# A change to a kernel

A Trainium2 kernel in raw Bass. Each change is traced through the code before it is run; then its result is given, and at the end why.

## The inputs

The reference program's inputs, by name, type and shape:

~~~text
x: float32 [128, 32, 512]
itok_B_78_3631: int32 [128]
itok_B_0_15: int32 [128]
itok_B_2_6: int32 [128]
L0_cond_log_dt: float32 [32]
L0_cond_C: float32 [32, 64, 2]
L0_cond_log_A_real: float32 [32, 64]
L0_cond_A_imag: float32 [32, 64]
L0_cond_D: float32 [32]
L1_cond_weights: float32 [16, 32, 32]
L2_cond_weights: float32 [16, 32, 32]
L3_cond_W_gate: float32 [1376, 512]
L3_cond_W_up: float32 [1376, 512]
L3_cond_W_down: float32 [512, 1376]
L3_cond_A_gate: float32 [1, 16, 16, 512]
L3_cond_B_gate: float32 [1, 16, 1376, 16]
L3_cond_A_up: float32 [1, 16, 16, 512]
L3_cond_B_up: float32 [1, 16, 1376, 16]
L3_cond_A_down: float32 [1, 16, 16, 1376]
L3_cond_B_down: float32 [1, 16, 512, 16]
~~~

## The kernel

This version passes the check below. Parts that the changes do not touch are left out, as marked.

~~~python
import math
from contextlib import ExitStack
import concourse.bass as bass
from concourse import mybir
ALU = mybir.AluOpType
ACT = mybir.ActivationFunctionType
F32 = mybir.dt.float32
F32R = mybir.dt.float32r
I32 = mybir.dt.int32
SP, ACTE = mybir.EngineType.SP, mybir.EngineType.Activation
B, C, T = 128, 32, 512
NS = 64
NCOND = 16
F = 1376
NA, RANK = 16, 16
P = 128
KT = T // P
FT = -(-F // P)
FTAIL = F - (FT - 1) * P
FP = FT * P
UI, UN = 32, T // 32
GB = P // C
NG = 2
BB = NG * GB
TB = BB * C
NBLK = B // BB
WGU = 2 * KT * FP
WCOLS = WGU + FT * T
NWC = 8
WC = WCOLS // NWC
NWP = 5
BJ = 2
BCH = [list(range(j, min(j + BJ, FT))) for j in range(0, FT, BJ)]
WA, WAD, WB, WBD = RANK * 2 * KT, RANK * FT, FT * 2 * P, T
XJ = (4, 7)
WBDJ = {2: (0, 1, 2), 3: (3, 4, 5), 4: (6, 7)}
AGJ = {5: (0, 1, 2), 6: (3, 4, 5), 7: (6, 7)}
AGSJ = 9
BDJ = 5
CHJ = {2 * c - 2: c for c in range(2, len(BCH))}
MIXJ = 9
ROUND = 12582912.0
PIC = 3.1415925
C1 = 6.28125
C2 = 2.0 * math.pi - C1
K_ID, K_BLK, K_T, K_PU, K_PV, K_S = 0, 128, 384, 896, 912, 944
K_N = 952
UCOLS, VCOLS = C * UN, C * UI
X_SB = UCOLS
X_SBH = UCOLS + C
X_COS = UCOLS + 2 * C
X_CB = X_COS + UCOLS
X_V = X_CB + C
X_N = X_V + VCOLS
def cond_resid_kernel(nc, xT, x, lens, idx, ssm, dskip, cst, w1t, w2, wall, ta, tad, tb, tbd, out):
    kpad = nc.dram_tensor("kpad", (C, P + T), F32, kind="Internal").ap()
    x1p = nc.dram_tensor("x1p", (B * C, T), F32, kind="Internal").ap()
    tm_d = nc.dram_tensor("tm_d", (NCOND, C, 2, C), F32, kind="Internal").ap()
    x1p_bct = x1p.rearrange("(b c) t -> b c t", c=C)
    ctx = ExitStack()
    with ctx:
        def sem(name):
            return ctx.enter_context(nc.semaphore(name))
        def sbin(stack):
            return lambda name, shape, dt=F32: stack.enter_context(nc.sbuf_tensor(name, shape, dt))
        ps = ctx.enter_context(nc.psum_tensor("ps", [P, 8, 512], F32))
        acc = [ps[:, g, :] for g in range(NG)]
        x3p = [ps[:, 2 + g, :] for g in range(NG)]
        wk = [ps[:, 4 + n, :] for n in range(2)]
        la = ps[:, 6, :]
        tdp = ps[:, 7, 0:TB]
        yp = [ps[:, n, :] for n in range(4)]
        kp = [ps[0:UN, 6 + n, :] for n in range(2)]
        wmp = ps[0:C, 5, :]
        def split_buffers(name, shape):
            hi = sbin(ctx)(name + "_hi", shape, F32R)
            with ExitStack() as raw_only:
                raw = sbin(raw_only)(name + "_raw", shape)
            return hi, raw, sbin(ctx)(name + "_lo", shape, F32R)
        sb = sbin(ctx)
        cs = sb("cs", [P, K_N])
        ixs = sb("ixs", [1, 2 * B], I32)
        w_hi, w_raw, w_lo = split_buffers("w", [P, WCOLS])
        wres = [w_hi[:], w_lo[:]]
        conv = ExitStack()
        prep = ExitStack()
        sb = sbin(prep)
        pk = sb("pk", [P, 5, C])
        dsk = sb("dsk", [1, C])
        xs = sb("xs", [P, X_N])
        kk = sb("kk", [P, X_N])
        ex = sb("ex", [P, UCOLS + VCOLS])
        sm = sb("sm", [P, 24, C])
        zer = sb("zer", [C, P])
        kf = sb("kf", [UN, C, UI])
        w1s = sb("w1s", [C, NCOND, C])
        w2s = sb("w2s", [C, NCOND, C])
        wms = sb("wms", [C, NCOND, 2, C])
        prep.close()
        sb = sbin(conv)
        us = [sb("us_hi", [P, 4, KT * B], F32R), sb("us_lo", [P, 4, KT * B], F32R)]
        ts_ = [sb("ts_hi", [P, 4, T], F32R), sb("ts_lo", [P, 4, T], F32R)]
        yo = sb("yo", [P, 4, T])
        ur = sb("ur", [P, 4, KT * B])
        tr = sb("tr", [P, 4, T])
        mk = sb("mk", [P, T])
        leni = sb("leni", [P, 1], I32)
        lenf = sb("lenf", [P, 1])
        conv.close()
        sb = sbin(ctx)
        adg_hi, adg_raw, adg_lo = split_buffers("adg", [P, BB * WAD])
        bg_hi, bg_raw, bg_lo = split_buffers("bg", [P, 2, BJ * 2 * P])
        bdg_hi, bdg_raw, bdg_lo = split_buffers("bdg", [P, WBD])
        x1s = [sb("x1_hi", [P, NG, T], F32R), sb("x1_lo", [P, NG, T], F32R)]
        x3s = [sb("x3_hi", [P, KT, TB], F32R), sb("x3_lo", [P, KT, TB], F32R)]
        tsb = sb("tsb", [P, 2, TB])
        th = [sb("t_hi", [P, 2, TB], F32R), sb("t_lo", [P, 2, TB], F32R)]
        sg = sb("sg", [P, 2, TB])
        ac = [sb("act_hi", [P, 2, TB], F32R), sb("act_lo", [P, 2, TB], F32R)]
        tdm = sb("tdm", [P, TB])
        tdt = [sb("tdt_hi", [P, TB], F32R), sb("tdt_lo", [P, TB], F32R)]
        ag_hi, ag_raw, ag_lo = split_buffers("ag", [P, BB * WA])
        io = sb("io", [P, 2, T])
        wbd = sb("wbd", [P, NG, 2, P], F32R)
        names = """pk cst small lens w12 zer kf kst kout wm wms tst u0 u1 tt0 tt1
            a1 dch ph ex tg kuv kps uhi thi usp0 usp1 usp2 usp3 tsp0 tsp1 tsp2 tsp3 whi wlo y0 y1 y2 y3
            ev0 ev1 ev2 ev3 yst0 yst1 done ag aghi aglo adg adhi adlo b0 b1 bhi blo bdg bdhi bdlo wbd
            xin xsum x1hi x1lo x3mm x3hi x3lo la tm th tl gu silu mul ahi alo down accin
            tdone tdm tdth tdtl accd accA accD ost wz""".split() + [f"wl{n}" for n in range(NWC)]
        s = {n: sem("s_" + n) for n in names}
        def at(eng, value):
            return value if isinstance(value, int) else eng.snap(value)
        wgu = [w[:, 0:WGU].rearrange("p (u k f) -> p u k f", u=2, k=KT) for w in wres]
        wdn = [w[:, WGU:WCOLS].rearrange("p (j t) -> p j t", j=FT) for w in wres]
# ... lines 135 to 137 left out
        def load_toeplitz(eng, h, p):
            src = kpad[bass.ds(h, 2), 0:T] if not isinstance(h, int) else kpad[h:h + 2, 0:T]
            src = bass.AP(src.tensor, src.offset, [[1, P], [P + T, 2], [1, T]])
            eng.dma_start(tr[:, 2 * p:2 * p + 2, :], src).then_inc(s[f"tt{p}"], 16)
        def rows_of(b):
            return b // GB, (b % GB) * C, (b % GB + 1) * C
        def entries(engine, i, which, count):
            row = ixs[0:1, bass.ds((i * 2 + which) * BB, BB)]
            _, values = nc.values_load_multi_w_load_instructions(row, engines=(engine,), min_val=0, max_val=count - 1)
            return [bass.ds(v, 1) for v in values]
        def load_ag(eng, e, batches):
            for b in batches:
                eng.dma_start(ag_raw[:, b * WA:(b + 1) * WA], ta[e[b]].rearrange("a p w -> (a p) w")
                              ).then_inc(s["ag"], 16)
        def load_wbd(eng, e, batches):
            for b in batches:
                g, p0, p1 = rows_of(b)
                eng.dma_start(wbd[p0:p1, g, :, p0:p1].bitcast(F32), tm_d[e[b]].rearrange("a c l d -> (a c) l d")
                              ).then_inc(s["wbd"], 16)
        def w_cols(n):
            return slice(n * WC, (n + 1) * WC)
        block = ctx.enter_context(nc.Block())
        @block.sync
        def _(sp):
            sp.dma_start(pk[:], ssm).then_inc(s["pk"], 16)
            sp.dma_start(cs[:], cst).then_inc(s["cst"], 16)
            sp.dma_start(w1s[:], w1t).then_inc(s["w12"], 16)
            sp.dma_start(w2s[:], w2).then_inc(s["w12"], 16)
            sp.dma_start(dsk[:], dskip).then_inc(s["small"], 16)
            sp.dma_start(leni[:], lens).then_inc(s["lens"], 16)
            sp.dma_start(ixs[:], idx).then_inc(s["small"], 16)
            for p in range(2):
                sp.dma_start(ur[:, 2 * p:2 * p + 2, :], xT[2 * p:2 * p + 2].rearrange("c p w -> p c w")
                             ).then_inc(s[f"u{p}"], 16)
            for n in range(NWC):
                sp.dma_start(w_raw[:, w_cols(n)], wall[:, w_cols(n)]).then_inc(s[f"wl{n}"], 16)
            sp.wait_ge(s["wms"], 2)
            sp.dma_start(tm_d.rearrange("s c l d -> c s l d"), wms[:]).then_inc(s["tst"], 16)
            def conv_io(it, last):
                nxt = [at(sp, it * 4 + 4 + 2 * p) for p in range(2)]
                here = [at(sp, it * 4 + 2 * p) for p in range(2)]
                for p in range(2):
                    if not last:
                        sp.wait_ge(s[f"usp{2 * p}"], it + 1)
                        sp.wait_ge(s[f"usp{2 * p + 1}"], it + 1)
                        sp.dma_start(ur[:, 2 * p:2 * p + 2, :],
                                     xT[bass.ds(nxt[p], 2)].rearrange("c p w -> p c w")).then_inc(s[f"u{p}"], 16)
                        sp.wait_ge(s[f"tsp{2 * p}"], it + 1)
                        sp.wait_ge(s[f"tsp{2 * p + 1}"], it + 1)
                        load_toeplitz(sp, nxt[p], p)
                    sp.wait_ge(s[f"ev{2 * p}"], it + 1)
                    sp.wait_ge(s[f"ev{2 * p + 1}"], it + 1)
                    sp.dma_start(x1p_bct[:, bass.ds(here[p], 2), :], yo[:, 2 * p:2 * p + 2, :]
                                 ).then_inc(s[f"yst{p}"], 16)
            with sp.Fori(0, C // 4 - 1) as it:
                conv_io(it, False)
            sp.wait_ge(s["wz"], 1)
            sp.wait_ge(s["tst"], 16)
            load_wbd(sp, entries(SP, 0, 1, NCOND), range(BB))
            load_ag(sp, entries(SP, 0, 0, NA), range(BB))
            sp.dma_start(io[:, 1, :], x[0:P, :]).then_inc(s["xin"], 16)
            conv_io(C // 4 - 1, True)
            sp.wait_ge(s["yst0"], 16 * C // 4)
            sp.wait_ge(s["yst1"], 16 * C // 4)
            sp.dma_start(io[:, 0, :], x1p[0:P, :]).then_inc(s["xin"], 16)
            sp.wait_ge(s["done"], 3)
            def load_adg(e, free):
                if free is not None:
                    sp.wait_ge(*free)
                for b in range(BB):
                    sp.dma_start(adg_raw[:, b * WAD:(b + 1) * WAD], tad[e[b]].rearrange("a p w -> (a p) w")
                                 ).then_inc(s["adg"], 16)
            def load_b(e, c, free):
                if free is not None:
                    sp.wait_ge(*free)
                o, w = BCH[c][0] * 2 * P, len(BCH[c]) * 2 * P
                for b in range(BB):
                    sp.dma_start(bg_raw[b * RANK:(b + 1) * RANK, c % 2, 0:w],
                                 tb[e[b], :, o:o + w].rearrange("a k w -> (a k) w")).then_inc(s[f"b{c % 2}"], 16)
            def load_bdg(e, free):
                if free is not None:
                    sp.wait_ge(*free)
                for b in range(BB):
                    sp.dma_start(bdg_raw[b * RANK:(b + 1) * RANK, :], tbd[e[b]].rearrange("a k w -> (a k) w")).then_inc(s["bdg"], 16)
            def load_x(i, g, stored=None):
                first = at(sp, i * TB + g * P)
                if stored is not None:
                    sp.wait_ge(s["ost"], stored)
                if g > 0:
                    sp.wait_ge(s["x1lo"], i * NG + g)
                sp.dma_start(io[:, 0, :], x1p[bass.ds(first, P), :]).then_inc(s["xin"], 16)
                sp.dma_start(io[:, 1, :], x[bass.ds(first, P), :]).then_inc(s["xin"], 16)
            e0 = entries(SP, 0, 0, NA)
            sp.sem_inc(s["ost"], 16)
            load_b(e0, 0, None)
            load_x(0, 1)
            load_b(e0, 1, None)
            load_adg(e0, None)
            load_bdg(e0, None)
            def block_io(i, last):
                here = entries(SP, i, 0, NA)
                for c in range(2, len(BCH) + 2):
                    free = (s["gu"], i * FT + BCH[c - 2][-1] + 1)
                    if c < len(BCH):
                        load_b(here, c, free)
                    elif not last:
                        load_b(ahead, c - len(BCH), free)
                    if c == 2 and not last:
                        load_x(i + 1, 0, i * 16 * NG + 16)
                    if c == 3 and not last:
                        ahead = entries(SP, i + 1, 0, NA)
                    if c == 4 and not last:
                        load_x(i + 1, 1)
                if not last:
                    load_adg(ahead, (s["tdone"], i + 1))
                    load_bdg(ahead, (s["accd"], i + 1))
                first = [at(sp, i * TB + g * P) for g in range(NG)]
                for g, name in enumerate(("accA", "accD")):
                    sp.wait_ge(s[name], i + 2)
                    sp.dma_start(out[bass.ds(first[g], P), :], io[:, g, :]).then_inc(s["ost"], 16)
            with sp.Fori(0, NBLK - 1) as i:
                block_io(i, False)
            block_io(NBLK - 1, True)
            sp.wait_ge(s["ost"], 16 * NG * NBLK + 16)
        @block.gpsimd
        def _(pool):
            nc.gpsimd.memset(zer[:], 0.0).then_inc(s["zer"], 1)
            nc.gpsimd.memset(wbd[:].bitcast(F32), 0.0).then_inc(s["wz"], 1)
            for n in range(NWP):
                pool.wait_ge(s["whi"], n + 1)
                nc.gpsimd.tensor_tensor(w_lo[:, w_cols(n)], w_raw[:, w_cols(n)],
                                        w_hi[:, w_cols(n)].bitcast(F32), ALU.subtract).then_inc(s["wlo"], 1)
            def lows(it):
                for k in range(4):
                    if k % 2 == 0:
                        pool.wait_ge(s["uhi"], it * 4 + k + 1)
                        nc.gpsimd.tensor_tensor(us[1][:, k, :], ur[:, k, :], us[0][:, k, :].bitcast(F32),
                                                ALU.subtract).then_inc(s[f"usp{k}"], 1)
                    pool.wait_ge(s["thi"], it * 4 + k + 1)
                    nc.gpsimd.tensor_tensor(ts_[1][:, k, :], tr[:, k, :], ts_[0][:, k, :].bitcast(F32),
                                            ALU.subtract).then_inc(s[f"tsp{k}"], 1)
            with pool.Fori(0, C // 4) as it:
                lows(it)
            for k in range(4):
                pool.wait_ge(s[f"tsp{k}"], C // 4)
            pool.wait_ge(s["usp0"], C // 4)
            pool.wait_ge(s["usp2"], C // 4)
            pool.wait_ge(s["yst0"], 16 * C // 4)
            pool.wait_ge(s["yst1"], 16 * C // 4)
            pool.sem_inc(s["done"], 1)
            pool.wait_ge(s["done"], 3)
            def block_sum(i, g):
                pool.wait_ge(s["xin"], (i * NG + g + 1) * 32)
                nc.gpsimd.tensor_tensor(io[:, 0, :], io[:, 0, :], io[:, 1, :], ALU.add).then_inc(s["xsum"], 1)
                pool.wait_ge(s["x1hi"], i * NG + g + 1)
                nc.gpsimd.tensor_tensor(x1s[1][:, g, :], io[:, 0, :], x1s[0][:, g, :].bitcast(F32),
                                        ALU.subtract).then_inc(s["x1lo"], 1)
            def ag_low(i):
                pool.wait_ge(s["aghi"], i + 1)
                nc.gpsimd.tensor_tensor(ag_lo[:], ag_raw[:], ag_hi[:].bitcast(F32), ALU.subtract
                                        ).then_inc(s["aglo"], 1)
            def bdg_low(i):
                pool.wait_ge(s["bdhi"], i + 1)
                nc.gpsimd.tensor_tensor(bdg_lo[:], bdg_raw[:], bdg_hi[:].bitcast(F32), ALU.subtract
                                        ).then_inc(s["bdlo"], 1)
            block_sum(0, 0)
            block_sum(0, 1)
            ag_low(0)
            def lows3(i, last):
                for j in range(FT):
                    m = P if j < FT - 1 else FTAIL
                    pool.wait_ge(s["ahi"], i * FT + j + 1)
                    nc.gpsimd.tensor_tensor(ac[1][0:m, j % 2, :], sg[0:m, j % 2, :], ac[0][0:m, j % 2, :].bitcast(F32),
                                            ALU.subtract).then_inc(s["alo"], 1)
                    if j in XJ and not last:
                        block_sum(i + 1, XJ.index(j))
                    if j == BDJ:
                        bdg_low(i)
                    if j == AGSJ and not last:
                        ag_low(i + 1)
            with pool.Fori(0, NBLK - 1) as i:
                lows3(i, False)
            lows3(NBLK - 1, True)
        @block.scalar
        def _(act):
            def w_high(chunks):
                for n in chunks:
                    act.wait_ge(s[f"wl{n}"], 16)
                    nc.scalar.activation(w_hi[:, w_cols(n)], w_raw[:, w_cols(n)], ACT.Copy).then_inc(s["whi"], 1)
            act.wait_ge(s["pk"], 16)
            nc.scalar.activation(sm[:, 0, :], pk[:, 4, :], ACT.Exp).then_inc(s["a1"], 1)
            nc.scalar.activation(sm[:, 1, :], pk[:, 0, :], ACT.Exp).then_inc(s["a1"], 1)
            act.wait_ge(s["ex"], 1)
            nc.scalar.activation(sm[:, 4, :], sm[:, 2, :], ACT.Tanh, scale=0.5).then_inc(s["a1"], 1)
            nc.scalar.activation(ex[:], ex[:], ACT.Exp).then_inc(s["a1"], 1)
            w_high(range(0, NWC // 2))
            act.wait_ge(s["ph"], 1)
            for lo, hi, off in ((0, X_COS, None), (X_COS, X_V, K_S + 4), (X_V, X_N, K_S + 3)):
                last = nc.scalar.activation(xs[:, lo:hi], xs[:, lo:hi], ACT.Sin,
                                            **({} if off is None else {"bias": cs[:, off:off + 1]}))
            last.then_inc(s["tg"], 1)
            act.wait_ge(s["wm"], 1)
            wm3 = wmp.rearrange("c (s d) -> c s d", d=C)
            nc.scalar.activation(wms[:, :, 0, :].bitcast(F32R), wm3, ACT.Copy).then_inc(s["wms"], 1)
            w_high(range(NWC // 2, NWC))
            act.wait_ge(s["zer"], 1)
            act.dma_start(kpad[:, 0:P - 1], zer[:, 0:P - 1]).then_inc(s["kout"], 16)
            act.wait_ge(s["kf"], 1)
            act.dma_start(kpad[:, P - 1:P - 1 + T].rearrange("h (i j) -> i h j", j=UI), kf[:]).then_inc(s["kout"], 16)
            act.wait_ge(s["kout"], 32)
            for p in range(2):
                load_toeplitz(act, 2 * p, p)
            def highs(it, first):
                for k in range(4):
                    act.wait_ge(s[f"u{k // 2}"], it * 16 + 16)
                    if not first:
                        act.wait_ge(s[f"y{k}"], it)
                    nc.scalar.activation(us[0][:, k, :], ur[:, k, :], ACT.Copy).then_inc(s["uhi"], 1)
                    act.wait_ge(s[f"tt{k // 2}"], it * 16 + 16)
                    nc.scalar.activation(ts_[0][:, k, :], tr[:, k, :], ACT.Copy).then_inc(s["thi"], 1)
            act.wait_ge(s["tst"], 16)
            highs(0, True)
            with act.Fori(1, C // 4) as it:
                highs(it, False)
            for k in range(4):
                act.wait_ge(s[f"y{k}"], C // 4)
            act.sem_inc(s["done"], 1)
            act.wait_ge(s["done"], 3)
            act.sem_inc(s["accA"], 1)
            def x1_hi(i, groups):
                for g in groups:
                    act.wait_ge(s["xsum"], i * NG + g + 1)
                    nc.scalar.activation(x1s[0][:, g, :], io[:, 0, :], ACT.Copy).then_inc(s["x1hi"], 1)
            def ag_hi_(i):
                act.wait_ge(s["ag"], (i + 1) * 16 * BB)
                nc.scalar.activation(ag_hi[:], ag_raw[:], ACT.Copy).then_inc(s["aghi"], 1)
            def adg_hi_(i):
                act.wait_ge(s["adg"], (i + 1) * 16 * BB)
                nc.scalar.activation(adg_hi[:], adg_raw[:], ACT.Copy).then_inc(s["adhi"], 1)
            def bdg_hi_(i):
                act.wait_ge(s["bdg"], (i + 1) * 16 * BB)
                nc.scalar.activation(bdg_hi[:], bdg_raw[:], ACT.Copy).then_inc(s["bdhi"], 1)
            def b_hi(i, c):
                w = len(BCH[c]) * 2 * P
                act.wait_ge(s[f"b{c % 2}"], (i * (len(BCH) // 2) + c // 2 + 1) * 16 * BB)
                nc.scalar.activation(bg_hi[:, c % 2, 0:w], bg_raw[:, c % 2, 0:w], ACT.Copy).then_inc(s["bhi"], 1)
            def x3_hi(i):
                for g in range(NG):
                    act.wait_ge(s["x3mm"], i * NG + g + 1)
                    nc.scalar.activation(x3s[0][:, :, g * P:(g + 1) * P],
                                         x3p[g].rearrange("p (k n) -> p k n", k=KT), ACT.Copy).then_inc(s["x3hi"], 1)
            def t_hi(i):
                act.wait_ge(s["tm"], i + 1)
                nc.scalar.activation(th[0][:], tsb[:], ACT.Copy).then_inc(s["th"], 1)
            def act_tile(i, j):
                m = P if j < FT - 1 else FTAIL
                act.wait_ge(s["gu"], i * FT + j + 1)
                nc.scalar.activation(sg[0:m, j % 2, :], wk[j % 2][0:m, 0:TB], ACT.Silu).then_inc(s["silu"], 1)
                act.wait_ge(s["mul"], i * FT + j + 1)
                nc.scalar.activation(ac[0][0:m, j % 2, :], sg[0:m, j % 2, :], ACT.Copy).then_inc(s["ahi"], 1)
            x1_hi(0, range(NG))
            ag_hi_(0)
            b_hi(0, 0)
            x3_hi(0)
            t_hi(0)
            act_tile(0, 0)
            b_hi(0, 1)
            adg_hi_(0)
            def act_block(i, last):
                for j in range(1, FT):
                    act_tile(i, j)
                    if j in CHJ:
                        b_hi(i, CHJ[j])
                    if j == BDJ:
                        bdg_hi_(i)
                    if last:
                        continue
                    if j == 2:
                        conds, adapters = entries(ACTE, i + 1, 1, NCOND), entries(ACTE, i + 1, 0, NA)
                        act.wait_ge(s["accin"], i + 1)
                    if j in WBDJ:
                        load_wbd(act, conds, WBDJ[j])
                    if j in AGJ:
                        load_ag(act, adapters, AGJ[j])
                    if j in XJ:
                        x1_hi(i + 1, (XJ.index(j),))
                    if j == AGSJ:
                        ag_hi_(i + 1)
                if not last:
                    x3_hi(i + 1)
                    b_hi(i + 1, 0)
                    t_hi(i + 1)
                act.wait_ge(s["tdm"], i + 1)
                nc.scalar.activation(tdt[0][:], tdm[:], ACT.Copy).then_inc(s["tdth"], 1)
                if not last:
                    act_tile(i + 1, 0)
                    b_hi(i + 1, 1)
                    adg_hi_(i + 1)
                act.wait_ge(s["accd"], i + 1)
                nc.scalar.activation(io[:, 0, :], acc[0], ACT.Copy).then_inc(s["accA"], 1)
            with act.Fori(0, NBLK - 1) as i:
                act_block(i, False)
            act_block(NBLK - 1, True)
        @block.vector
        def _(dve):
            chain = [0]
            def link(ins):
                chain[0] += 1
                ins.then_inc(s["dch"], 1)
                dve.wait_ge(s["dch"], chain[0])
            V = nc.vector
            dve.wait_ge(s["a1"], 2)
            dve.wait_ge(s["cst"], 16)
            def v(n):
                return sm[:, n, :]
            DT, EA, A_, BI, TH = 0, 1, 2, 3, 4
# ... lines 454 to 458 left out
            def outer(dst, col, powers, n):
                return V.tensor_tensor(dst.rearrange("p (h n) -> p h n", n=n),
                                       v(col).unsqueeze(2).to_broadcast([P, C, n]),
                                       powers.unsqueeze(1).to_broadcast([P, C, n]), ALU.mult)
# ... lines 463 to 468 left out
            V.tensor_copy(xs[:, X_CB:X_CB + C], v(BI))
            link(V.tensor_scalar(xs[:, X_SBH:X_SBH + C], v(BI), 0.5, None, ALU.mult))
            i2p = 1.0 / (2.0 * math.pi)
            col = [cs[:, K_S + n:K_S + n + 1] for n in range(8)]
# ... lines 473 to 525 left out
            link(V.tensor_tensor(uc3, xs[:, X_COS:X_COS + UCOLS].rearrange("p (h n) -> p h n", n=UN),
                                 v(PP).unsqueeze(2).to_broadcast([P, C, UN]), ALU.mult))
            link(V.tensor_tensor(kk[:, 0:UCOLS], kk[:, UCOLS:2 * UCOLS], kk[:, 0:UCOLS], ALU.subtract))
            V.tensor_tensor(kk[:, 0:UCOLS], kk[:, 0:UCOLS], ex[:, 0:UCOLS], ALU.mult)
            V.tensor_tensor(xs[:, X_V:X_N], xs[:, X_V:X_N], ex[:, UCOLS:], ALU.mult).then_inc(s["kuv"], 1)
            dve.wait_ge(s["wms"], 1)
            V.tensor_tensor(wms[:, :, 1, :].bitcast(F32R), wmp.rearrange("c (s d) -> c s d", d=C),
                            wms[:, :, 0, :], ALU.subtract).then_inc(s["wms"], 1)
            dve.wait_ge(s["kps"], 1)
            for n in range(2):
                last = V.tensor_scalar(kf[:].rearrange("i h j -> i (h j)")[:, n * 512:(n + 1) * 512], kp[n], 2.0,
                                       None, ALU.mult)
            link(last)
            dve.wait_ge(s["small"], 32)
            d0 = kf[0:1, :, 0:1].rearrange("i h j -> i (h j)")
            V.tensor_tensor(d0, d0, dsk[:], ALU.add).then_inc(s["kf"], 1)
            dve.wait_ge(s["lens"], 16)
            link(V.tensor_copy(lenf[:], leni[:]))
            link(V.tensor_scalar(mk[:], tvals, lenf[:, 0:1], None, ALU.is_lt))
            def w_low(chunks):
                for n in chunks:
                    dve.wait_ge(s["whi"], n + 1)
                    V.tensor_tensor(w_lo[:, w_cols(n)], w_raw[:, w_cols(n)],
                                    w_hi[:, w_cols(n)].bitcast(F32), ALU.subtract).then_inc(s["wlo"], 1)
            def evac(it, first):
                def u_low(k):
                    dve.wait_ge(s["uhi"], it * 4 + k + 1)
                    V.tensor_tensor(us[1][:, k, :], ur[:, k, :], us[0][:, k, :].bitcast(F32),
                                    ALU.subtract).then_inc(s[f"usp{k}"], 1)
                def out_of_psum(k):
                    dve.wait_ge(s[f"y{k}"], it + 1)
                    if not first:
                        dve.wait_ge(s[f"yst{k // 2}"], it * 16)
                    V.tensor_tensor(yo[:, k, :], yp[k], mk[:], ALU.mult).then_inc(s[f"ev{k}"], 1)
                u_low(1)
                out_of_psum(0)
                u_low(3)
                out_of_psum(1)
                if first:
                    w_low(range(NWP, NWC))
                out_of_psum(2)
                out_of_psum(3)
            evac(0, True)
            with dve.Fori(1, C // 4) as it:
                evac(it, False)
            dve.wait_ge(s["ev3"], C // 4)
            dve.wait_ge(s["usp1"], C // 4)
            dve.wait_ge(s["usp3"], C // 4)
            dve.sem_inc(s["done"], 1)
            dve.wait_ge(s["done"], 3)
            dve.sem_inc(s["accD"], 1)
            def x3_lo(i):
                for g in range(NG):
                    dve.wait_ge(s["x3hi"], i * NG + g + 1)
                    V.tensor_tensor(x3s[1][:, :, g * P:(g + 1) * P], x3p[g].rearrange("p (k n) -> p k n", k=KT),
                                    x3s[0][:, :, g * P:(g + 1) * P].bitcast(F32), ALU.subtract
                                    ).then_inc(s["x3lo"], 1)
            def t_mask(i):
                dve.wait_ge(s["la"], i + 1)
                V.tensor_tensor(tsb[:], la.rearrange("p (u n) -> p u n", u=2),
                                blk.unsqueeze(1).to_broadcast([P, 2, TB]), ALU.mult).then_inc(s["tm"], 1)
            def t_low(i):
                dve.wait_ge(s["th"], i + 1)
                V.tensor_tensor(th[1][:], tsb[:], th[0][:].bitcast(F32), ALU.subtract).then_inc(s["tl"], 1)
            def b_low(i, c):
                w = len(BCH[c]) * 2 * P
                dve.wait_ge(s["bhi"], i * len(BCH) + c + 1)
                V.tensor_tensor(bg_lo[:, c % 2, 0:w], bg_raw[:, c % 2, 0:w],
                                bg_hi[:, c % 2, 0:w].bitcast(F32), ALU.subtract).then_inc(s["blo"], 1)
            def adg_low(i):
                dve.wait_ge(s["adhi"], i + 1)
                V.tensor_tensor(adg_lo[:], adg_raw[:], adg_hi[:].bitcast(F32), ALU.subtract
                                ).then_inc(s["adlo"], 1)
            def act_mul(i, j):
                m = P if j < FT - 1 else FTAIL
                dve.wait_ge(s["silu"], i * FT + j + 1)
                V.tensor_tensor(sg[0:m, j % 2, :], sg[0:m, j % 2, :], wk[j % 2][0:m, TB:2 * TB], ALU.mult
                                ).then_inc(s["mul"], 1)
# ... lines 604 to 608 left out
            b_low(0, 1)
            adg_low(0)
            def dve_block(i, last):
                for j in range(1, FT):
                    act_mul(i, j)
                    if j in CHJ:
                        b_low(i, CHJ[j])
                if not last:
                    x3_lo(i + 1)
                    b_low(i + 1, 0)
                dve.wait_ge(s["tdone"], i + 1)
                V.tensor_tensor(tdm[:], tdp, blk, ALU.mult).then_inc(s["tdm"], 1)
                if not last:
                    t_mask(i + 1)
                    t_low(i + 1)
                dve.wait_ge(s["tdth"], i + 1)
                V.tensor_tensor(tdt[1][:], tdm[:], tdt[0][:].bitcast(F32), ALU.subtract).then_inc(s["tdtl"], 1)
                if not last:
                    act_mul(i + 1, 0)
                    b_low(i + 1, 1)
                    adg_low(i + 1)
                dve.wait_ge(s["accd"], i + 1)
                V.tensor_copy(io[:, 1, :], acc[1]).then_inc(s["accD"], 1)
            with dve.Fori(0, NBLK - 1) as i:
                dve_block(i, False)
            dve_block(NBLK - 1, True)
        @block.tensor
        def _(pe):
            mm = nc.tensor.matmul
            pe.wait_ge(s["kst"], 1)
            for c in range(NCOND):
                last = mm(wmp[:, c * C:(c + 1) * C], w1s[:, c, :], w2s[:, c, :], start=True, stop=True)
            last.then_inc(s["wm"], 1)
            pe.wait_ge(s["kuv"], 1)
            for h in range(C):
                n, o = h // (C // 2), h % (C // 2) * UI
                last = mm(kp[n][:, o:o + UI], kk[:, h * UN:(h + 1) * UN],
                          xs[:, X_V + h * UI:X_V + (h + 1) * UI], start=True, stop=True)
            last.then_inc(s["kps"], 1)
            PASSES = ((0, 0), (0, 1), (1, 0))
            def conv_block(it, first):
                for k in range(4):
                    pe.wait_ge(s[f"usp{k}"], it + 1)
                    pe.wait_ge(s[f"tsp{k}"], it + 1)
                    if not first:
                        pe.wait_ge(s[f"ev{k}"], it)
                    for c in range(KT):
                        for a, b in PASSES:
                            last = mm(yp[k][:, c * P:T], us[a][:, k, c * P:(c + 1) * P], ts_[b][:, k, 0:T - c * P],
                                      start=(c == 0 and a + b == 0), stop=(c == KT - 1 and a == 1))
                    last.then_inc(s[f"y{k}"], 1)
            conv_block(0, True)
            with pe.Fori(1, C // 4) as it:
                conv_block(it, False)
            pe.wait_ge(s["wlo"], NWC)
            def mix_transposed(i):
                for g in range(NG):
                    for k in range(KT):
                        for a, b in PASSES:
                            last = mm(x3p[g][:, k * P:(k + 1) * P], x1s[a][:, g, k * P:(k + 1) * P],
                                      wbd[:, g, b, :], start=(a + b == 0), stop=(a == 1))
                    last.then_inc(s["x3mm"], 1)
            def lora_a(i):
                for u in range(2):
                    for k in range(KT):
                        for a, b in PASSES:
                            w = (ag_hi[:], ag_lo[:])[a].rearrange("p (n w) -> p n w", w=2 * KT)[:, :, u * KT + k]
                            last = mm(la[:, u * TB:(u + 1) * TB], w, x3s[b][:, k, :],
                                      start=(u == 0 and k == 0 and a + b == 0), stop=(k == KT - 1 and a == 1),
                                      skip_group_check=True)
                last.then_inc(s["la"], 1)
            def gate_up(i, j):
# ... lines 681 to 690 left out
                if j % BJ == 0:
                    pe.wait_ge(s["blo"], i * len(BCH) + c + 1)
                for u in range(2):
                    for a, b in PASSES:
                        o = (j % BJ * 2 + u) * P
                        rows = (bg_hi[:, c % 2, o:o + m], bg_lo[:, c % 2, o:o + m])[a]
                        last = mm(out_[u], rows, th[b][:, u, :],
                                  start=False, stop=(u == 1 and a == 1), skip_group_check=True)
                last.then_inc(s["gu"], 1)
            def start_acc(i):
                for g in range(NG):
                    for n, (a, b) in enumerate(PASSES):
                        last = mm(acc[g], wbd[:, g, a, :], x1s[b][:, g, :], start=(n == 0), stop=False,
                                  skip_group_check=True)
                last.then_inc(s["accin"], 1)
            def down(i, j):
# ... lines 707 to 710 left out
                def project(a, b):
                    for g in range(NG):
                        mm(acc[g], act_[a][:, g * P:(g + 1) * P], wdn[b][0:m, j, :], start=False, stop=False,
                           skip_group_check=True)
# ... lines 715 to 720 left out
                for a, b in PASSES:
                    last = mm(tdp, adv[a], act_[b], start=(j == 0 and a + b == 0),
                              stop=(j == FT - 1 and a == 1), skip_group_check=True)
                last.then_inc(s["tdone" if j == FT - 1 else "down"], 1)
            def lora_b_down(i):
                for g in range(NG):
                    for a, b in PASSES:
                        rows = (bdg_hi[:], bdg_lo[:])[b]
                        last = mm(acc[g], tdt[a][:, g * P:(g + 1) * P], rows, start=False, stop=(a == 1),
                                  skip_group_check=True)
                last.then_inc(s["accd"], 1)
            def next_mix(i):
                pe.wait_ge(s["x1lo"], i * NG + NG)
                pe.wait_ge(s["wbd"], (i + 1) * 16 * BB)
                mix_transposed(i)
            next_mix(0)
            pe.wait_ge(s["x3lo"], NG)
            pe.wait_ge(s["aglo"], 1)
            lora_a(0)
            gate_up(0, 0)
            def pe_block(i, last):
# ... lines 742 to 755 left out
                if not last:
                    pe.wait_ge(s["x3lo"], i * NG + 2 * NG)
                    pe.wait_ge(s["aglo"], i + 2)
                    lora_a(i + 1)
# ... lines 760 to 768 left out
def kernel(**inputs):
# ... lines 770 to 776 left out
    def twice(a):
        return np.concatenate([a.T, a.T], axis=0)
# ... lines 779 to 793 left out
    def hidden(w):
        o = np.zeros((P, KT, FP), np.float32)
        o[:, :, :F] = w.T.reshape(KT, P, F).transpose(1, 0, 2)
        return o.reshape(P, KT * FP)
# ... lines 798 to 820 left out
    for name, a in arrays.items():
        a = np.ascontiguousarray(a)
        feeds["in_" + name] = a
        args.append(nc.dram_tensor("in_" + name, a.shape, mb.dt.from_np(a.dtype), kind="ExternalInput").ap())
    args.append(nc.dram_tensor("out_x", (B * C, T), mb.dt.from_np(np.dtype("float32")), kind="ExternalOutput").ap())
# ... lines 826 to 829 left out
~~~

## The check

Each version is built for the chip and then run in the instruction-level simulator with its race detector on. The run must end, and the outputs must be finite and agree with the reference within bounds. A version can fail by a data race, a semaphore race, a deadlock, NaN or inf, wrong values, a read of memory that it has not written, or a refusal by the build. The simulator fills memory that was never written with NaN and refuses most reads of bytes that still belong to an earlier tile.

## Change 1, to the kernel above

~~~diff
--- before.py
+++ after.py
@@ -28,16 +28,17 @@
 WCOLS = WGU + FT * T
 NWC = 8
 WC = WCOLS // NWC
+NW0 = 2
 NWP = 5
 BJ = 2
 BCH = [list(range(j, min(j + BJ, FT))) for j in range(0, FT, BJ)]
 WA, WAD, WB, WBD = RANK * 2 * KT, RANK * FT, FT * 2 * P, T
 XJ = (4, 7)
-WBDJ = {2: (0, 1, 2), 3: (3, 4, 5), 4: (6, 7)}
-AGJ = {5: (0, 1, 2), 6: (3, 4, 5), 7: (6, 7)}
+WBDJ = {2: (0, 1), 3: (2, 3), 4: (4, 5), 5: (6, 7)}
+AGJ = {6: (0, 1, 2), 7: (3, 4, 5), 8: (6, 7)}
 AGSJ = 9
 BDJ = 5
-CHJ = {2 * c - 2: c for c in range(2, len(BCH))}
+CHJ = {2 * c - 1: c for c in range(2, len(BCH))}
 MIXJ = 9
 ROUND = 12582912.0
 PIC = 3.1415925
@@ -80,6 +81,8 @@
         sb = sbin(ctx)
         cs = sb("cs", [P, K_N])
         ixs = sb("ixs", [1, 2 * B], I32)
+        leni = sb("leni", [P, 1], I32)
+        lenf = sb("lenf", [P, 1])
         w_hi, w_raw, w_lo = split_buffers("w", [P, WCOLS])
         wres = [w_hi[:], w_lo[:]]
         conv = ExitStack()
@@ -104,8 +107,6 @@
         ur = sb("ur", [P, 4, KT * B])
         tr = sb("tr", [P, 4, T])
         mk = sb("mk", [P, T])
-        leni = sb("leni", [P, 1], I32)
-        lenf = sb("lenf", [P, 1])
         conv.close()
         sb = sbin(ctx)
         adg_hi, adg_raw, adg_lo = split_buffers("adg", [P, BB * WAD])
@@ -171,8 +172,15 @@
                              ).then_inc(s[f"u{p}"], 16)
             for n in range(NWC):
                 sp.dma_start(w_raw[:, w_cols(n)], wall[:, w_cols(n)]).then_inc(s[f"wl{n}"], 16)
+            sp.wait_ge(s["small"], 32)
+            load_ag(sp, entries(SP, 0, 0, NA), range(BB))
+            sp.dma_start(io[:, 1, :], x[0:P, :]).then_inc(s["xin"], 16)
             sp.wait_ge(s["wms"], 2)
             sp.dma_start(tm_d.rearrange("s c l d -> c s l d"), wms[:]).then_inc(s["tst"], 16)
+            first_mixes = entries(SP, 0, 1, NCOND)
+            sp.wait_ge(s["wz"], 1)
+            sp.wait_ge(s["tst"], 16)
+            load_wbd(sp, first_mixes, range(BB))
             def conv_io(it, last):
                 nxt = [at(sp, it * 4 + 4 + 2 * p) for p in range(2)]
                 here = [at(sp, it * 4 + 2 * p) for p in range(2)]
@@ -191,11 +199,6 @@
                                  ).then_inc(s[f"yst{p}"], 16)
             with sp.Fori(0, C // 4 - 1) as it:
                 conv_io(it, False)
-            sp.wait_ge(s["wz"], 1)
-            sp.wait_ge(s["tst"], 16)
-            load_wbd(sp, entries(SP, 0, 1, NCOND), range(BB))
-            load_ag(sp, entries(SP, 0, 0, NA), range(BB))
-            sp.dma_start(io[:, 1, :], x[0:P, :]).then_inc(s["xin"], 16)
             conv_io(C // 4 - 1, True)
             sp.wait_ge(s["yst0"], 16 * C // 4)
             sp.wait_ge(s["yst1"], 16 * C // 4)
@@ -227,38 +230,31 @@
                     sp.wait_ge(s["x1lo"], i * NG + g)
                 sp.dma_start(io[:, 0, :], x1p[bass.ds(first, P), :]).then_inc(s["xin"], 16)
                 sp.dma_start(io[:, 1, :], x[bass.ds(first, P), :]).then_inc(s["xin"], 16)
-            e0 = entries(SP, 0, 0, NA)
-            sp.sem_inc(s["ost"], 16)
-            load_b(e0, 0, None)
-            load_x(0, 1)
-            load_b(e0, 1, None)
-            load_adg(e0, None)
-            load_bdg(e0, None)
-            def block_io(i, last):
-                here = entries(SP, i, 0, NA)
-                for c in range(2, len(BCH) + 2):
-                    free = (s["gu"], i * FT + BCH[c - 2][-1] + 1)
-                    if c < len(BCH):
-                        load_b(here, c, free)
-                    elif not last:
-                        load_b(ahead, c - len(BCH), free)
-                    if c == 2 and not last:
-                        load_x(i + 1, 0, i * 16 * NG + 16)
-                    if c == 3 and not last:
-                        ahead = entries(SP, i + 1, 0, NA)
-                    if c == 4 and not last:
-                        load_x(i + 1, 1)
-                if not last:
-                    load_adg(ahead, (s["tdone"], i + 1))
-                    load_bdg(ahead, (s["accd"], i + 1))
+            def store_out(i):
                 first = [at(sp, i * TB + g * P) for g in range(NG)]
                 for g, name in enumerate(("accA", "accD")):
                     sp.wait_ge(s[name], i + 2)
                     sp.dma_start(out[bass.ds(first[g], P), :], io[:, g, :]).then_inc(s["ost"], 16)
-            with sp.Fori(0, NBLK - 1) as i:
-                block_io(i, False)
-            block_io(NBLK - 1, True)
-            sp.wait_ge(s["ost"], 16 * NG * NBLK + 16)
+            def block_io(i, first, last):
+                e = entries(SP, i, 0, NA)
+                if first:
+                    load_x(0, 1)
+                load_b(e, 0, None if first else (s["gu"], (i - 1) * FT + BCH[-2][-1] + 1))
+                load_b(e, 1, None if first else (s["gu"], i * FT))
+                load_adg(e, None if first else (s["tdone"], i))
+                load_bdg(e, None if first else (s["accd"], i))
+                if not first:
+                    store_out(i - 1)
+                for c in range(2, len(BCH)):
+                    load_b(e, c, (s["gu"], i * FT + BCH[c - 2][-1] + 1))
+                    if c < 4 and not last:
+                        load_x(i + 1, c - 2, i * 16 * NG if c == 2 and not first else None)
+            block_io(0, True, False)
+            with sp.Fori(1, NBLK - 1) as i:
+                block_io(i, False, False)
+            block_io(NBLK - 1, False, True)
+            store_out(NBLK - 1)
+            sp.wait_ge(s["ost"], 16 * NG * NBLK)
         @block.gpsimd
         def _(pool):
             nc.gpsimd.memset(zer[:], 0.0).then_inc(s["zer"], 1)
@@ -269,10 +265,6 @@
                                         w_hi[:, w_cols(n)].bitcast(F32), ALU.subtract).then_inc(s["wlo"], 1)
             def lows(it):
                 for k in range(4):
-                    if k % 2 == 0:
-                        pool.wait_ge(s["uhi"], it * 4 + k + 1)
-                        nc.gpsimd.tensor_tensor(us[1][:, k, :], ur[:, k, :], us[0][:, k, :].bitcast(F32),
-                                                ALU.subtract).then_inc(s[f"usp{k}"], 1)
                     pool.wait_ge(s["thi"], it * 4 + k + 1)
                     nc.gpsimd.tensor_tensor(ts_[1][:, k, :], tr[:, k, :], ts_[0][:, k, :].bitcast(F32),
                                             ALU.subtract).then_inc(s[f"tsp{k}"], 1)
@@ -280,8 +272,6 @@
                 lows(it)
             for k in range(4):
                 pool.wait_ge(s[f"tsp{k}"], C // 4)
-            pool.wait_ge(s["usp0"], C // 4)
-            pool.wait_ge(s["usp2"], C // 4)
             pool.wait_ge(s["yst0"], 16 * C // 4)
             pool.wait_ge(s["yst1"], 16 * C // 4)
             pool.sem_inc(s["done"], 1)
@@ -330,7 +320,7 @@
             act.wait_ge(s["ex"], 1)
             nc.scalar.activation(sm[:, 4, :], sm[:, 2, :], ACT.Tanh, scale=0.5).then_inc(s["a1"], 1)
             nc.scalar.activation(ex[:], ex[:], ACT.Exp).then_inc(s["a1"], 1)
-            w_high(range(0, NWC // 2))
+            w_high(range(0, NW0))
             act.wait_ge(s["ph"], 1)
             for lo, hi, off in ((0, X_COS, None), (X_COS, X_V, K_S + 4), (X_V, X_N, K_S + 3)):
                 last = nc.scalar.activation(xs[:, lo:hi], xs[:, lo:hi], ACT.Sin,
@@ -339,7 +329,7 @@
             act.wait_ge(s["wm"], 1)
             wm3 = wmp.rearrange("c (s d) -> c s d", d=C)
             nc.scalar.activation(wms[:, :, 0, :].bitcast(F32R), wm3, ACT.Copy).then_inc(s["wms"], 1)
-            w_high(range(NWC // 2, NWC))
+            w_high(range(NW0, NWC))
             act.wait_ge(s["zer"], 1)
             act.dma_start(kpad[:, 0:P - 1], zer[:, 0:P - 1]).then_inc(s["kout"], 16)
             act.wait_ge(s["kf"], 1)
@@ -412,8 +402,11 @@
                         bdg_hi_(i)
                     if last:
                         continue
+                    if j == 1:
+                        conds = entries(ACTE, i + 1, 1, NCOND)
+                    if j == 4:
+                        adapters = entries(ACTE, i + 1, 0, NA)
                     if j == 2:
-                        conds, adapters = entries(ACTE, i + 1, 1, NCOND), entries(ACTE, i + 1, 0, NA)
                         act.wait_ge(s["accin"], i + 1)
                     if j in WBDJ:
                         load_wbd(act, conds, WBDJ[j])
@@ -432,9 +425,10 @@
                 if not last:
                     act_tile(i + 1, 0)
                     b_hi(i + 1, 1)
-                    adg_hi_(i + 1)
                 act.wait_ge(s["accd"], i + 1)
                 nc.scalar.activation(io[:, 0, :], acc[0], ACT.Copy).then_inc(s["accA"], 1)
+                if not last:
+                    adg_hi_(i + 1)
             with act.Fori(0, NBLK - 1) as i:
                 act_block(i, False)
             act_block(NBLK - 1, True)
@@ -557,7 +551,9 @@
                     if not first:
                         dve.wait_ge(s[f"yst{k // 2}"], it * 16)
                     V.tensor_tensor(yo[:, k, :], yp[k], mk[:], ALU.mult).then_inc(s[f"ev{k}"], 1)
+                u_low(0)
                 u_low(1)
+                u_low(2)
                 out_of_psum(0)
                 u_low(3)
                 out_of_psum(1)
@@ -569,8 +565,8 @@
             with dve.Fori(1, C // 4) as it:
                 evac(it, False)
             dve.wait_ge(s["ev3"], C // 4)
-            dve.wait_ge(s["usp1"], C // 4)
-            dve.wait_ge(s["usp3"], C // 4)
+            for k in range(4):
+                dve.wait_ge(s[f"usp{k}"], C // 4)
             dve.sem_inc(s["done"], 1)
             dve.wait_ge(s["done"], 3)
             dve.sem_inc(s["accD"], 1)
@@ -626,9 +622,10 @@
                 if not last:
                     act_mul(i + 1, 0)
                     b_low(i + 1, 1)
-                    adg_low(i + 1)
                 dve.wait_ge(s["accd"], i + 1)
                 V.tensor_copy(io[:, 1, :], acc[1]).then_inc(s["accD"], 1)
+                if not last:
+                    adg_low(i + 1)
             with dve.Fori(0, NBLK - 1) as i:
                 dve_block(i, False)
             dve_block(NBLK - 1, True)
~~~

### Trace

1. Hunks in order.
 - Constants: `NW0 = 2`; `WBDJ` becomes j 2..5; `AGJ` becomes j 6..8; `CHJ` becomes `2c-1`.
 - `leni`, `lenf` move from the conv stack to the ctx stack, before `w`.
 - SP start: a `small` wait, then `load_ag`, the load of `io[:, 1, :]` and `load_wbd` come before the conv loop. They leave their place after it.
 - SP main loop: rewritten as `store_out` plus `block_io(i, first, last)`. The `sem_inc` on `ost` goes, and the `ost` totals drop by 16.
 - Pool: `lows` loses the `usp0`/`usp2` work and the final waits on them.
 - ACT: `w_high` is split at 2; `conds` is read at j=1 and `adapters` at j=4; `adg_hi_` follows `accA`.
 - DVE: `evac` gains `u_low(0)` and `u_low(2)`, with final waits on all four `usp`; `adg_low` follows `accD`.

2. Space. With FT=11, WCOLS is 16896, so w hi and lo take 135168 bytes. `cs` takes 3808 and `ixs` 1024, so the stacks start at 140000, plus 8 for the moved pair (64 if each is padded to 32).
 Main stack: adg 11264, bg 8192, bdg 4096, x1 8192, x3 8192, tsb 2048, th 4096, sg 2048, ac 4096, tdm 1024, tdt 2048, ag 8192, io 4096, wbd 2048. The sum is 69632.
 The total is at most 209696, against about 208 KiB. It fits.

3. Do the early loads land on live conv or prep bytes? Offsets are from the stack base.
 - Prep ends at 39936: 640+128+8576+8576+6144+3072+512+4096+2048+2048+4096.
 - Conv: us to 16384, ts to 32768, yo to 40960, ur to 49152, tr to 57344, mk to 59392.
 - Main: `ag_hi` is 55296..59392, `ag_raw` (same bytes as `ag_lo`) 59392..63488, io 63488..67584, wbd 67584..69632.
 `ag_raw` starts exactly where `mk` ends. In the old layout `leni` sat at 59392 and would have been hit; the move removes it. `ag_hi` does overlap `mk`, but `ag_hi_(0)` runs after `act.wait_ge(s["done"], 3)`, and DVE reaches its `done` increment after its last use of `mk`.

4. Are the early sources ready? `sp.wait_ge(s["small"], 32)` counts both `dskip` and `idx` in full, so `ixs` has landed before `entries`. `load_wbd` follows `wz` ≥ 1 (Pool's second instruction) and `tst` ≥ 16. `tst` comes from a DMA issued after `wms` ≥ 2. The chain behind `wms` is DVE, ACT and PE prep work; nothing in the printed part of it waits for SP's conv loop. `xin` gets 16 from x early and 16 from x1p after both `yst` waits, and Pool asks for 32, so both halves are needed.

5. ACT `w_high(0..1)`, then 2..7 after `wms`. Pool waits `whi` up to 5 and DVE up to 8. ACT issues all eight before `highs`. Pool's `zer` memset precedes its `whi` waits, so `kpad` does not depend on them.

6. DVE `u_low(0)` and `u_low(2)`: what was under `us_lo` (8192..16384)? The tail of `xs` and `kk`. PE reads both for `kps`, and DVE passed `dve.wait_ge(s["kps"], 1)`. PE had waited `kuv`.
 Next is the write after read against the conv matmuls. At trip it, DVE has passed `y{k}` ≥ it in `out_of_psum(k)` of trip it-1, so PE has finished with `us_lo[:, k]`. The read of `ur` follows `uhi`, which ACT raises after `u`. SP reloads `ur` after both `usp`. Both inputs and the output are in SBUF at partition 0.

7. Can `u_low(2)` before `out_of_psum(0)` lock? Trip 0: ACT k=0..2 needs `u0`, `u1`, `tt0`, none behind DVE evacuation. Trip 3: `uhi` ≥ 15 needs `y2` ≥ 3, already passed in DVE trip 2. It needs `u1` ≥ 64 from SP trip 2, which waits `usp2`, `usp3` ≥ 3 and `ev0`, `ev1` ≥ 3, all from DVE trip 2. It also needs `tt0` ≥ 64, behind `tsp0`, `tsp1` ≥ 3, which Pool gives independently. Trip 7 is the same with 7. No cycle. The two final waits dropped from Pool reappear in the DVE loop over all four `usp`, before `done`.

8. SP bg slots. BCH is [0,1],[2,3],[4,5],[6,7],[8,9],[10]. For i=1, chunk 0 waits `gu` ≥ 0·11+10: the last user of slot 0 was chunk 4, j 9. Chunk 1 waits ≥ 11: chunk 5, j 10. At i=8 they are 87 and 88; at i=15, 164 and 165. Chunk 2 waits i·11+2, chunk 3 +4, chunk 4 +6, chunk 5 +8. Each names the last tile of the chunk two before. `b0` and `b1` still gain three chunks a block, matching `i * 3 + c // 2 + 1`.

9. io reuse. Without the seed, the stores before block i's chunk 2 sum to 32i. `load_x(i + 1, 0, i * 16 * NG)` waits exactly that, so both halves are stored. At i=0 there is no wait: does the io load race with Pool's `block_sum(0,1)`? SP has just waited `gu` ≥ 2; PE's first gate-up follows `next_mix(0)`, which waits `x1lo` ≥ 2. That closes it. `load_x(i+1, 1)` waits `x1lo` ≥ 2(i+1)+1. The final wait is 16·2·16 = 512, equal to the 32 stores.

10. Does the new SP order lock? `store_out(i-1)` precedes chunk 2 of block i. `accA` needs `act_tile(i,0)` and `b_hi(i,1)`; chunks 0 and 1 are already issued. `accD` is alike. Then `load_x(i+1,1)` stands before chunk 4: it needs Pool at j=4, hence `gu` for j=4, hence chunk 2, issued. ACT's `x1_hi` at j=4 needs `xsum`, which needs `xin`, issued at c=2. Chunk 4 is not wanted until ACT's j=7. In block 0 `load_x(0,1)` comes first and waits `x1lo` ≥ 1, which needs neither bg nor adg.

11. `CHJ` is now {3:2, 5:3, 7:4, 9:5}. `b_hi(i,2)` follows `act_tile(i,3)`, which needs `gu` for j=3 only. PE wants chunk 2 at j=4, chunk 3 at j=6, chunk 5 at j=10, converted after tile 9. The slot being overwritten was released several `gu` counts before.

12. ACT loads. `accin` is still waited at j=2 before the first `load_wbd`; both tables cover 0..7. wbd is finished at j=5 and `next_mix` waits its full count. `ag_hi_` at j=9 waits (i+2)·128 after the last issue at j=8. Live values are at most conds plus adapters, as before. On SP, sixteen became eight in the loop.

13. `adg_hi_` and `adg_low` now follow the accumulator copies. PE's `down(i+1,0)` needs `adlo`, while ACT waits `accd` of block i. The order inside `pe_block` and `down` is partly left out. The acc banks are single, so block i+1's accumulation needs `accA`/`accD` first; both are raised before the adg work. SP issues the adg load before `store_out`. No cycle shows in the printed lines.

14. Weighing. No printed line gives a fault. The riskiest access is the early DMA into `ag_raw` during the conv phase, closed by `mk` ending at 59392 and by `leni`/`lenf` having moved. The residual risk is the unseen PE order against the later `adg_low`. The forecast is that the version passes.

Verdict before the run: it passes the check (chance of passing: 86 in 100).

### Result

The version passed the check.

## Why change 1 passed

A near version failed with a data race:

~~~text
RaceCondition: Single-core race (core 0)
WRITE(ag_raw) without proper synchronization with prior op WRITE(leni) that updates s_lens to 16, but this WRITE only waited on s_lens >= 0. Both are SDMA packets (numbered per (queue, engine) ring, over the whole run, in the order their producers registered them): prior is packets on HWDGE queue of SP (qSPDynamicHW) engines 0,1,2,3,4,5,6,7,8,9,10,11,12,13,14,15 (#5 on engine 0); current is packets on HWDGE queue of SP (qSPDynamicHW) engines 0,1,2,3,4,5,6,7,8,9,10,11,12,13,14,15 (#17 on engine 0): same ring (engine 0), but no packet from #5 up to (not including) #17 carries DMB or WB, and a bi [cut]
[cut]
~~~

From that version to this one:

~~~diff
--- before.py
+++ after.py
@@ -82,4 +82,6 @@
         cs = sb("cs", [P, K_N])
         ixs = sb("ixs", [1, 2 * B], I32)
+        leni = sb("leni", [P, 1], I32)
+        lenf = sb("lenf", [P, 1])
         w_hi, w_raw, w_lo = split_buffers("w", [P, WCOLS])
         wres = [w_hi[:], w_lo[:]]
@@ -106,6 +108,4 @@
         tr = sb("tr", [P, 4, T])
         mk = sb("mk", [P, T])
-        leni = sb("leni", [P, 1], I32)
-        lenf = sb("lenf", [P, 1])
         conv.close()
         sb = sbin(ctx)
~~~

The easiest place to break is the early `load_ag(sp, entries(SP, 0, 0, NA), range(BB))`, which now writes `ag_raw` while the convolution buffers are live. Counted from the base of the stacks, the conv buffers up to `mk` end at byte 59392 and `ag_raw` takes 59392 to 63488; `io` and `wbd` lie above it, and the prep buffers end at 39936. With `leni` and `lenf` in the conv stack after `mk`, they began at 59392, exactly on `ag_raw`.

The near version's message names that pair: `WRITE(ag_raw)` against `WRITE(leni)`, with `s_lens` waited only to 0. SP waits `sp.wait_ge(s["small"], 32)`, which says nothing about `lens`. Both writes were on the same SP ring. By the Trainium skill's page on DMA engines, that does not order their completion, and a completion semaphore does. `lenf` shared the region too, so DVE's later use of the lengths would likely have been hit; that pair is not in the message.

The lines `leni = sb("leni", [P, 1], I32)` and `lenf = sb("lenf", [P, 1])`, now in the lasting stack, give them bytes of their own. `ag_hi` still overlaps `mk`, but its write follows `act.wait_ge(s["done"], 3)`. In the kernel before the change, `load_ag` came after the conv loop, whose `ev` waits put it behind the use of the lengths.

The trace in hindsight. The forecast was right, and step 3 decided it by the true cause: its offsets recount exactly. Step 7 is false in "which Pool gives independently": `lows` waits `thi`, which ACT raises after its own waits on `u`, `y` and `tt`; for `tsp1` ≥ 3 all of these lead to earlier trips, so no cycle. Step 11 is false in "needs `gu` for j=3 only": `act_tile` also waits `mul`. It is false too in "released several `gu` counts before": chunk 2 is converted after `gu` reaches 4 in block 0 and its slot was free at 2, so two counts. Step 13, that the accumulation needs `accA`/`accD` first, rested on left-out lines of `pe_block`. The pass settles in the simulator its doubt about the moved `adg_low`, and nothing about the chip.

To carry over. When a DMA is hoisted into an earlier phase of a kernel whose closed stacks share addresses, add up the byte range it writes and compare it with every buffer still live there, small ones at the end of a stack included. For any overlap, find a wait that puts the DMA behind both the last write and the last read of that buffer; a wait on the semaphore of its load alone does not cover its readers.
